# A change to a kernel

A Trainium2 kernel in raw Bass. Each change is traced through the code before it is run; then its result is given, and at the end why.

## The inputs

From the reference program:

~~~python
kernel_name = 'mk_adaln_ffn_d1_seqx_r2_1dd338'
~~~

The reference program's inputs, by name, type and shape:

~~~text
x: float32 [4, 1024, 512]
cond_512: float32 [4, 256]
L0_cond_W: float32 [1536, 512]
L0_cond_b: float32 [512]
L0_ffn_w1: float32 [2048, 512]
L0_ffn_b1: float32 [2048]
L0_ffn_w2: float32 [512, 2048]
L0_ffn_b2: float32 [512]
~~~

## The kernel

This version passes the check below. Parts that the changes do not touch are left out, as marked.

~~~python
from contextlib import ExitStack
import concourse.bass as bass
from concourse import mybir
ALU = mybir.AluOpType
ACT = mybir.ActivationFunctionType
AX = mybir.AxisListType
F32 = mybir.dt.float32
F32R = mybir.dt.float32r
BF16 = mybir.dt.bfloat16
I32 = mybir.dt.int32
I16 = mybir.dt.int16
I8 = mybir.dt.int8
U8 = mybir.dt.uint8
P = 128
TB = 512
EPS = 1e-8
LOWEST = -3.0e38
INT_EDGE = 2.0 ** 31
BANKS = 8
CONDB_AT, B1_AT = 64, 128
def adaln_quantized_ffn(nc, x, cond, cond_w, cond_b, w1, b1, w2, b2, out):
    B, S, D = x.shape
    C = cond.shape[1]
    F = w1.shape[0]
    T = B * S
    NB = T // TB
    KD = D // P
    FT = F // P
    TJ = TB // P
    KC = 2 * KD
    CK = C // P
    Q = P // 4
    SLOTS = NB // 2
    FQ = FT // 4
    WC = 4 * D
    HB = FT * TB
    assert S == 2 * TB and D == TB and F == WC and NB == 2 * B == 2 * KD and NB % 4 == 0
    x_blocks = x.rearrange("b s d -> (b s) d").rearrange("(n p j) d -> n p (j d)", p=P, j=TJ)
    out_blocks = out.rearrange("b s d -> (b s) d").rearrange("(n p j) d -> n p (j d)", p=P, j=TJ)
    cw_rows = cond_w.rearrange("(k p) o -> p k o", p=P)
    w1_chunks = w1.rearrange("(c j p) d -> c p j d", p=P, j=4)
    w2_chunks = w2.rearrange("(c p) f -> c p f", p=P)
    spill = nc.dram_tensor("hidden_spill", [SLOTS, P, HB], F32, kind="Internal").ap()
    with ExitStack() as ctx:
        def sb(name, shape, dt=F32, stack=ctx):
            return stack.enter_context(nc.sbuf_tensor(name, shape, dt))
        def sem(name):
            return ctx.enter_context(nc.semaphore(name))
        ident = sb("ident", [P, P])
        ident_bf = sb("ident_bf", [P, P], BF16)
        ones_row = sb("ones_row", [1, P])
        fold = sb("fold", [P, B])
        condb_col = sb("condb_col", [P, KD])
        b1_col = sb("b1_col", [P, FT])
# ... lines 55 to 63 left out
        wmax = sb("wmax", [P, 2, 4])
# ... lines 65 to 82 left out
        pool_r = sb("pool_r", [P, NB * 1024])
        pool_q = sb("pool_q", [P, 2 * WC])
        with ExitStack() as first:
            x_in = sb("x_in", [P, 2, TJ, D], F32, first)
            x_hi = sb("x_hi", [P, 2, KD, TB], F32R, first)
            x_lo = sb("x_lo", [P, 2, KD, TB], F32R, first)
            cw_hi = sb("cw_hi", [P, KD, D], F32R, first)
            cw_lo = sb("cw_lo", [P, KD, D], F32R, first)
        hidden = sb("hidden", [P, SLOTS * HB])
        raw = hidden[:, 2 * HB:4 * HB]
        cw_in = pool_r[:, 0:KD * D].rearrange("p (k o) -> p k o", k=KD)
        cw_rest = pool_r[:, KD * D:3 * KD * D].rearrange("p (k o) -> p k o", k=KC)
        w_steps = pool_r[:, 3 * KD * D:3 * KD * D + WC // 4].bitcast(I8)
        w_bf = pool_r[:, 3 * KD * D + WC // 4:3 * KD * D + WC // 4 + WC // 2].bitcast(BF16)
        rows = pool_r[:, 15 * WC // 4:4 * WC]
        cond_rows = rows[0:B, 0:C].rearrange("b (k p) -> b k p", k=CK)
        condb_rows = rows[0:KD, C:C + P]
        b1_rows = rows[0:FT, C + P:C + 2 * P]
        bias_in = rows[:, 0:(KD + CK) * Q].rearrange("p (k q) -> p k q", q=Q)
        act_q = pool_r[:, :].bitcast(BF16)
        x_res = pool_r
        w_in = pool_q[:, :].rearrange("p (b c) -> p b c", b=2)
# ... lines 105 to 109 left out
        bank = [ctx.enter_context(nc.psum_tensor(f"bank{i}", [P, 512], F32)) for i in range(BANKS)]
        XT = bank[0:4]
        REL = bank[4:6]
        WT = [bank[6][:, :].bitcast(BF16), bank[7][:, :].bitcast(BF16)]
        x0_landed = sem("x0_landed")
        x_landed = [sem("x_landed0"), sem("x_landed1")]
        cw_landed = [sem(f"cw_landed{k}") for k in range(KD)]
        rest_landed = sem("rest_landed")
        rows_landed = sem("rows_landed")
        b2_landed = sem("b2_landed")
        w_landed = [sem("w_landed0"), sem("w_landed1")]
        zeroed = sem("zeroed")
        ident_ready = sem("ident_ready")
        dve_step = sem("dve_step")
        cols_turned = sem("cols_turned")
        cw_hi_ready = sem("cw_hi_ready")
        cw_lo_ready = sem("cw_lo_ready")
        x_turned = sem("x_turned")
        hi_ready = sem("hi_ready")
        lo_ready = sem("lo_ready")
        rel_done = sem("rel_done")
        rel_taken = sem("rel_taken")
# ... lines 132 to 136 left out
        w_taken = sem("w_taken")
# ... lines 138 to 154 left out
        xres_landed = [sem("xres_landed0"), sem("xres_landed1")]
# ... lines 156 to 162 left out
        stored = [sem("stored0"), sem("stored1")]
# ... lines 164 to 166 left out
        @block.sync
        def _(sp):
            def load_x(n, par):
                sp.dma_start(x_in[:, par, :, :].rearrange("p j d -> p (j d)"),
                             x_blocks[bass.ds(n, 1), :, :].rearrange("a p c -> (a p) c")
                             ).then_inc(x_landed[par], 16)
            def load_w(chunks, n, par):
                dst = w_in[:, par, :]
                src = chunks[bass.ds(n, 1)]
                if chunks is w1_chunks:
                    dst = dst.rearrange("p (j d) -> p j d", j=4)
                    src = src.rearrange("a p j d -> (a p) j d")
                else:
                    src = src.rearrange("a p f -> (a p) f")
                sp.dma_start(dst, src).then_inc(w_landed[par], 16)
            def load_half(h, landed):
                half = slice(h * TJ // 2, (h + 1) * TJ // 2)
                sp.dma_start(x_in[:, 0, half, :].rearrange("p j d -> p (j d)"),
                             x_blocks[0, :, half.start * D:half.stop * D]).then_inc(landed, 16)
            def load_cw(chunks):
                for k in chunks:
                    sp.dma_start(cw_in[:, k, :], cw_rows[:, k, :]).then_inc(cw_landed[k], 16)
            load_half(0, x0_landed)
            load_cw(range(KD // 2))
            load_half(1, x_landed[0])
            sp.dma_start(cond_rows, cond.rearrange("b (k p) -> b k p", p=P)).then_inc(rows_landed, 16)
            sp.dma_start(condb_rows, cond_b.rearrange("(k p) -> k p", p=P)).then_inc(rows_landed, 16)
            sp.dma_start(b1_rows, b1.rearrange("(k p) -> k p", p=P)).then_inc(rows_landed, 16)
            load_cw(range(KD // 2, KD))
            load_x(1, 1)
            load_w(w1_chunks, 0, 0)
            load_w(w1_chunks, 1, 1)
# ... lines 199 to 201 left out
            for n in range(2):
                sp.wait_ge(x_turned, KD * (n + 1))
                load_x(n + 2, n)
                sp.wait_ge(w_steps_ready, 4 * (n + 1))
                load_w(w1_chunks, n + 2, n)
            sp.dma_start(cw_rest, cw_rows[:, KD:3 * KD, :]).then_inc(rest_landed, 16)
            sp.dma_start(b2_b[:, :], b2.partition_broadcast(P)).then_inc(b2_landed, 16)
            with sp.Fori(1, 3) as it:
                for par in range(2):
# ... lines 211 to 215 left out
            with sp.Fori(0, SLOTS // 2) as it:
                for par in range(2):
                    n = 2 * it + par
                    sp.wait_ge(spilled[par], 16 + 16 * FQ * it)
                    for q in range(FQ):
                        sp.wait_ge(h_taken, BANKS + FT * n + 4 * (q + 1))
                        sp.dma_start(
                            spill[bass.ds(n, 1), :, q * 4 * TB:(q + 1) * 4 * TB].rearrange("a p c -> (a p) c"),
                            hidden[:, bass.ds(n * HB + q * 4 * TB, 4 * TB)]).then_inc(spilled[par], 16)
            for i in range(SLOTS):
                sp.wait_ge(h_done, FT * (2 * i + 2))
                sp.wait_ge(xres_landed[i % 2], 16 * (i // 2))
                sp.dma_start(x_res[:, i * WC:(i + 1) * WC], x_blocks[i + SLOTS]).then_inc(xres_landed[i % 2], 16)
            for par in range(2):
                sp.wait_ge(spilled[par], 16 + 16 * FQ * SLOTS // 2)
            def reload(n, it, par):
                sp.wait_ge(reloaded[par], 16 + 16 * FQ * it)
                for q in range(FQ):
                    sp.wait_ge(hid_ready, 2 + FQ * n + q + 1)
                    sp.dma_start(
                        hidden[:, bass.ds(n * HB + q * 4 * TB, 4 * TB)],
                        spill[bass.ds(n, 1), :, q * 4 * TB:(q + 1) * 4 * TB].rearrange("a p c -> (a p) c")
                    ).then_inc(reloaded[par], 16)
            def store(n, slot, blk, par):
                sp.wait_ge(y_taken, 2 + n + 1)
                sp.dma_start(out_blocks[bass.ds(blk, 1), :, :].rearrange("a p c -> (a p) c"),
                             x_res[:, bass.ds(slot * WC, WC)]).then_inc(stored[par], 16)
            with sp.Fori(0, SLOTS // 2) as it:
                for par in range(2):
                    reload(2 * it + par, it, par)
                for par in range(2):
                    n = 2 * it + par
                    store(n, n, n + SLOTS, par)
                    sp.wait_ge(stored[par], 16 * (it + 1))
                    sp.wait_ge(xres_landed[par], 16 * (SLOTS // 2 + it))
                    sp.dma_start(x_res[:, bass.ds(n * WC, WC)],
                                 x_blocks[bass.ds(n, 1), :, :].rearrange("a p c -> (a p) c")
                                 ).then_inc(xres_landed[par], 16)
            for n in range(SLOTS - 1):
                store(n + SLOTS, n, n, n % 2)
            n = SLOTS - 1
            for i, (j, _, cols) in enumerate(last_pieces):
                sp.wait_ge(y_taken, 2 + NB - 1 + i + 1)
                sp.dma_start(out_blocks[n, :, j * D + cols.start:j * D + cols.stop],
                             x_res[:, n * WC + j * D + cols.start:n * WC + j * D + cols.stop]
                             ).then_inc(stored[1], 16)
            sp.wait_ge(stored[0], 16 * SLOTS)
            sp.wait_ge(stored[1], 16 * (SLOTS - 1 + len(last_pieces)))
        @block.gpsimd
        def _(pool):
            pool.memset(ident[:, :], 0.0).then_inc(zeroed, 1)
            pool.memset(ident_bf[:, :], 0.0).then_inc(zeroed, 1)
            pool.wait_ge(zeroed, 2)
            for m in (ident, ident_bf):
                pool.affine_select(out=m[:, :], in_=m[:, :], compare_op=ALU.not_equal, fill=1.0, base=0,
                                   pattern=[[-1, P]], channel_multiplier=1).then_inc(ident_ready, 1)
        @block.tensor
        def _(pe):
            pe.sem_inc(w_turned, 1)
            pe.wait_ge(ident_ready, 2)
            def keep_warm(products, moving, free_bank):
                for _ in range(products):
                    pe.matmul(free_bank[:, 0:moving.shape[-1]], ident_bf[:, :], moving, start=True, stop=True)
            def turn_x(n, it, par):
                pe.wait_ge(x_landed[par], 16 * (it + 1))
                for k in range(KD):
                    pe.wait_ge(lo_ready, KD * (n - 1) + k + 1)
                    for j in range(TJ):
                        mm = pe.transpose(XT[k][:, j * P:(j + 1) * P], x_in[:, par, j, k * P:(k + 1) * P],
                                          ident[:, :])
                    mm.then_inc(x_turned, 1)
            def relation(n, par, ot):
                pe.wait_ge(rel_taken, KD * n + ot + 1)
                for k in range(KD):
                    if ot == 0:
                        pe.wait_ge(lo_ready, KD * n + k + 1)
                        pe.wait_ge(cw_lo_ready, k + 1)
                    for m, (w, v) in enumerate(((cw_hi, x_hi), (cw_hi, x_lo), (cw_lo, x_hi))):
                        mm = pe.matmul(REL[ot % 2][:, :], w[:, k, ot * P:(ot + 1) * P], v[:, par, k, :],
                                       start=(k == 0 and m == 0), stop=(k == KD - 1 and m == 2))
                mm.then_inc(rel_done, 1)
            def turn_w(n, half):
                if half == 0:
                    pe.wait_ge(w_bf_ready, 1 + n + 1)
                pe.wait_ge(w_taken, 1 + 2 * n + half)
                for t in range(8):
                    c = (8 * half + t) * P
                    mm = pe.transpose(WT[half][:, t * P:(t + 1) * P], w_bf[:, c:c + P], ident_bf[:, :])
                mm.then_inc(w_turned, 1)
            for h, landed in enumerate((x0_landed, x_landed[0])):
                keep_warm((20, 9)[h], ident_bf[:, :], REL[0])
                pe.wait_ge(landed, 16)
                for k in range(KD):
                    for j in range(h * TJ // 2, (h + 1) * TJ // 2):
                        mm = pe.transpose(XT[k][:, j * P:(j + 1) * P], x_in[:, 0, j, k * P:(k + 1) * P],
                                          ident[:, :])
                    if h == 1:
                        mm.then_inc(x_turned, 1)
            pe.wait_ge(rows_landed, 48)
            turned = bank[7]
            for k in range(CK):
                pe.transpose(turned[:, k * B:(k + 1) * B], cond_rows[:, k, :], ident[0:B, 0:B])
            pe.transpose(turned[:, CONDB_AT:CONDB_AT + KD], condb_rows, ident[0:KD, 0:KD])
            pe.transpose(turned[:, B1_AT:B1_AT + FT], b1_rows, ident[0:FT, 0:FT]).then_inc(cols_turned, 1)
            with pe.Fori(0, NB // 2 - 1) as it:
                for par in range(2):
                    n = 2 * it + par
                    relation(n, par, 0)
                    turn_x(n + 1, it + par, 1 - par)
                    for ot in range(1, KD):
                        relation(n, par, ot)
                    for half in range(2):
                        turn_w(n, half)
            n = NB - 2
            relation(n, 0, 0)
            turn_x(n + 1, NB // 2 - 1, 1)
            for ot in range(1, KD):
                relation(n, 0, ot)
            for half in range(2):
                turn_w(n, half)
            pe.wait_ge(mean_ready, 2)
            pe.wait_ge(lo_ready, KD * (NB - 1) + 1)
            pe.wait_ge(rest_landed, 16)
            for k in range(KC):
                v = bias_in[:, k if k < KD else KD + (k - KD) % CK, :]
                mm = pe.matmul(XT[0][(k % 4) * Q:(k % 4 + 1) * Q, :], v, cw_rest[:, k, :],
# ... lines 342 to 354 left out
            def spread_peak(count, moving, free_bank):
                pe.wait_ge(top_ready, count)
                pe.transpose(XT[0][0:1, 0:P], col[:, :], ident[:, :]).then_inc(top_turned, 1)
                keep_warm(2, moving, free_bank)
                pe.wait_ge(peak_ready, count)
                pe.matmul(XT[1][:, 0:1], ones_row[:, :], peak[:, :], start=True, stop=True
                          ).then_inc(peak_spread, 1)
            for half in range(2):
                turn_w(n, half)
            pe.wait_ge(rel_taken, 2 + NB * KD - 1)
            keep_warm(1, w1_t[:, 0, 0:TB], bank[4])
            spread_peak(1, w1_t[:, 0, 0:TB], bank[4])
            pe.wait_ge(sw_ready, NB)
# ... lines 368 to 374 left out
            def product1(n, ft):
                pe.wait_ge(h_taken, FT * n + ft + 1)
                for k in range(KD):
                    mm = pe.matmul(bank[ft % BANKS][:, :], w1_t[:, k, ft * P:(ft + 1) * P],
                                   act_q[:, bass.ds(n * (KD * TB) + k * TB, TB)],
                                   start=(k == 0), stop=(k == KD - 1))
                mm.then_inc(h_done, 1)
# ... lines 382 to 401 left out
            def product2(n, par, tiles, first=False):
                for ft in range(FT):
                    if first and ft < 4:
                        pe.wait_ge(first_hid_ready, ft + 1)
                    elif ft % 4 == 0:
                        pe.wait_ge(hid_ready, 2 + FQ * n + ft // 4 + 1)
                    for j in tiles:
                        mm = pe.matmul(bank[TJ * par + j][:, :], hid_q[par][:, ft, j * P:(j + 1) * P],
                                       w2_t[:, ft, :], start=(ft == 0), stop=(ft == FT - 1))
                mm.then_inc(y_done, 1)
# ... lines 412 to 431 left out
        def _(act):
            def take_hi(n, par, chunks=range(KD)):
                for k in chunks:
                    act.wait_ge(x_turned, KD * n + k + 1)
                    act.activation(x_hi[:, par, k, :], XT[k][:, :], ACT.Copy,
                                   accum_out=xsum[:, bass.ds(n * KD + k, 1)]).then_inc(hi_ready, 1)
            def quantize_w(n, par, w2_rows):
                act.wait_ge(winv_ready, n + 1)
                act.wait_ge(w_bf_ready, 1 + n)
                for j in range(4):
                    s = 0 if w2_rows else j
                    act.activation(w_steps[:, j * D:(j + 1) * D], w_in[:, par, j * D:(j + 1) * D], ACT.Copy,
                                   scale=winv[:, par, s:s + 1]).then_inc(w_steps_ready, 1)
            def take_w1(n, half):
                act.wait_ge(w_turned, 1 + 2 * n + half + 1)
                for j in range(2):
                    ft = 4 * n + 2 * half + j
                    ins = act.activation(
                        w1_t[:, :, bass.ds(ft * P, P)],
                        WT[half][:, j * KD * P:(j + 1) * KD * P].rearrange("p (k f) -> p k f", k=KD), ACT.Copy)
                ins.then_inc(w_taken, 1)
            def take_w2(n, half):
                act.wait_ge(w_turned, 1 + 2 * n + half + 1)
                act.activation(w2_t[:, 8 * half:8 * half + 8, bass.ds((n - KD) * P, P)],
                               WT[half][:, :].rearrange("p (f d) -> p f d", f=8), ACT.Copy
                               ).then_inc(w_taken, 1)
            act.sem_inc(act_q_ready, 2)
            act.sem_inc(act_steps_ready, SLOTS + 1)
            def take_cw(k):
                act.wait_ge(cw_landed[k], 16)
                act.activation(cw_hi[:, k, :], cw_in[:, k, :], ACT.Copy).then_inc(cw_hi_ready, 1)
            for k in range(KD // 2):
                take_cw(k)
            take_hi(0, 0, range(KD // 2))
            for k in range(KD // 2, KD):
                take_cw(k)
                take_hi(0, 0, [k])
            with act.Fori(0, KD // 2) as it:
# ... lines 470 to 485 left out
            def quantize_act(n, b):
                act.wait_ge(act_q_ready, 1 + n)
                for k in range(KD):
                    ins = act.activation(act_steps[:, k * TB:(k + 1) * TB],
                                         raw[:, bass.ds((n * KD + k) * TB, TB)], ACT.Identity,
                                         scale=s_in_inv[:, 0:1], bias=bias1_inv[:, k, bass.ds(b, 1)])
                ins.then_inc(act_steps_ready, 1)
                act.wait_ge(act_steps_ready, SLOTS + 1 + n + 1)
                act.activation(act_q[:, bass.ds(n * (KD * TB), KD * TB)], act_steps, ACT.Copy
                               ).then_inc(act_q_ready, 1)
# ... lines 496 to 499 left out
            def quantize_hidden(n, slot, q):
                act.wait_ge(hid_ready, FQ * n + q + 1)
                for f in range(4):
                    ft = 4 * q + f
                    ins = act.activation(steps[:, q % 2, f, :], hidden[:, bass.ds(slot * HB + ft * TB, TB)],
                                         ACT.Copy, scale=s_quant[:, ft:ft + 1])
                ins.then_inc(steps_ready, 1)
# ... lines 507 to 522 left out
        def _(dve):
            done = [0]
            def step(ins):
                done[0] += 1
                ins.then_inc(dve_step, 1)
                dve.wait_ge(dve_step, done[0])
            def mark(ins):
                done[0] += 1
                ins.then_inc(dve_step, 1)
                return done[0]
            def take_lo(n, par, chunks=range(KD)):
                for k in chunks:
                    dve.wait_ge(hi_ready, KD * n + k + 1)
                    dve.tensor_tensor(x_lo[:, par, k, :], XT[k][:, :], x_hi[:, par, k, :].bitcast(F32),
                                      ALU.subtract).then_inc(lo_ready, 1)
            def take_relation(n, ot):
                dve.wait_ge(rel_done, KD * n + ot + 1)
                dve.tensor_scalar(raw[:, bass.ds((n * KD + ot) * TB, TB)], REL[ot % 2][:, :], 1.0, None,
                                  ALU.mult, ALU.max, accum_out=raw_max[:, bass.ds(n * KD + ot, 1)]
                                  ).then_inc(rel_taken, 1)
            def scale_w(n, it, par, w2_rows):
                base = done[0] + 2 * n
                cols = 1 if w2_rows else 4
                dve.wait_ge(w_landed[par], 16 * (it + 1))
                dve.tensor_reduce(wmax[:, par, 0:cols], w_in[:, par, :].rearrange("p (j d) -> p j d", j=cols),
                                  AX.X, ALU.max, apply_absolute_value=True).then_inc(dve_step, 1)
                dve.wait_ge(dve_step, base + 1)
                dve.tensor_scalar(wmax[:, par, 0:cols], wmax[:, par, 0:cols], EPS, 1.0 / 127.0, ALU.max, ALU.mult
                                  ).then_inc(dve_step, 1)
                dve.wait_ge(dve_step, base + 2)
                dve.tensor_copy(sw2[:, bass.ds(n - KD, 1)] if w2_rows else sw1[:, bass.ds(4 * n, 4)],
                                wmax[:, par, 0:cols]).then_inc(sw_ready, 1)
                dve.reciprocal(winv[:, par, 0:cols], wmax[:, par, 0:cols]).then_inc(winv_ready, 1)
            def cast_w(n):
                dve.wait_ge(w_steps_ready, 4 * (n + 1))
                dve.wait_ge(w_turned, 1 + 2 * n)
                dve.tensor_copy(w_bf, w_steps).then_inc(w_bf_ready, 1)
            step(dve.memset(ones_row[:, :], 1.0))
            step(dve.memset(hmax[:, :], LOWEST))
            step(dve.memset(raw_max[:, :], LOWEST))
            dve.sem_inc(rel_taken, 2)
            dve.sem_inc(w_bf_ready, 1)
            def take_cw_lo(k):
                dve.wait_ge(cw_landed[k], 16)
                dve.wait_ge(cw_hi_ready, k + 1)
                dve.tensor_tensor(cw_lo[:, k, :], cw_in[:, k, :], cw_hi[:, k, :].bitcast(F32), ALU.subtract
                                  ).then_inc(cw_lo_ready, 1)
            for k in range(KD // 2):
                take_cw_lo(k)
            take_lo(0, 0, range(KD // 2))
            for k in range(KD // 2, KD):
                take_cw_lo(k)
                take_lo(0, 0, [k])
            dve.wait_ge(ident_ready, 1)
            step(dve.tensor_reduce(fold[:, :], ident[:, :].rearrange("p (g q) -> p q g", q=Q)[:, 0:B, :],
                                   AX.X, ALU.add))
            dve.wait_ge(cols_turned, 1)
            step(dve.memset(rows[:, 0:(KD + CK) * Q], 0.0))
            step(dve.tensor_copy(bias_in[:, KD:KD + CK, 0:B],
                                 bank[7][:, 0:CK * B].rearrange("p (k b) -> p k b", k=CK)))
            step(dve.tensor_copy(condb_col[:, :], bank[7][:, CONDB_AT:CONDB_AT + KD]))
            dve.tensor_copy(b1_col[:, :], bank[7][:, B1_AT:B1_AT + FT]).then_inc(w_taken, 2)
            def phase1_block(n, it, par, w2_rows, last, means=False):
                if last:
                    scale_w(n, it, par, w2_rows)
                    dve.wait_ge(bias_done, 1)
                    dve.tensor_copy(bias_parts, XT[0][:, :]).then_inc(parts_ready, 1)
                    take_relation(n, 0)
                else:
                    take_relation(n, 0)
                    scale_w(n, it, par, w2_rows)
                    take_lo(n + 1, 1 - par, range(KD - 1))
                take_relation(n, 1)
                if not last:
                    take_lo(n + 1, 1 - par, [KD - 1])
                if last:
                    cast_w(n)
                    done[0] += 2 * NB
                    dve.wait_ge(bias_done, 2)
                    for k in range(KD):
                        ins = dve.tensor_scalar(bias1[:, k, :], XT[3][:, k * B:(k + 1) * B],
                                                condb_col[:, k:k + 1], None, ALU.add)
                    step(ins)
                take_relation(n, 2)
                if not last:
                    cast_w(n)
                if last:
                    dve.wait_ge(rel_taken, 2 + NB * KD - 1)
                    step(dve.tensor_tensor(top1[:, :, :], by_batch[:, 0], by_batch[:, 1], ALU.max))
                    step(dve.tensor_tensor(top1[:, :, :], top1[:, :, :],
                                           bias1[:, :, :].rearrange("p k b -> p b k"), ALU.add))
                    step(dve.tensor_reduce(col[:, :], top1[:, :, :], AX.XY, ALU.max))
                elif means:
                    halves = xsum[:, :].rearrange("p (b h k) -> p h k b", h=2, k=KD)
                    dve.wait_ge(hi_ready, NB * KD)
                    dve.tensor_tensor(bias_in[:, 0:KD, 0:B], halves[:, 0], halves[:, 1], ALU.add
                                      ).then_inc(mean_ready, 1)
                    dve.wait_ge(mean_ready, 1)
                    dve.tensor_scalar(bias_in[:, 0:KD, 0:B], bias_in[:, 0:KD, 0:B], 1.0 / S, None, ALU.mult
                                      ).then_inc(mean_ready, 1)
                take_relation(n, 3)
            by_batch = raw_max[:, :].rearrange("p (b h k) -> p h b k", h=2, k=KD)
            with dve.Fori(0, KD // 2) as it:
                for par in range(2):
                    phase1_block(2 * it + par, it, par, False, False)
            for n in range(KD, NB - 1):
                phase1_block(n, n // 2, n % 2, True, False, means=(n == NB - 2))
            phase1_block(NB - 1, NB // 2 - 1, 1, True, True)
            def scale_of(count, scale, inverse):
                dve.wait_ge(top_turned, count)
                row = XT[0][0:1, 0:P]
                dve.tensor_scalar(row, row, 1.0 / 255.0, EPS / 255.0, ALU.mult, ALU.max, accum_out=peak[:, :]
                                  ).then_inc(peak_ready, 1)
                dve.wait_ge(peak_spread, count)
                inverted = mark(dve.reciprocal(inverse[:, :], XT[1][:, 0:1]))
                copied = mark(dve.tensor_copy(scale[:, :], XT[1][:, 0:1]))
                return inverted, copied
            n = NB - 1
            dve.wait_ge(rel_taken, 2 + NB * KD)
            dve.tensor_scalar(col[:, :], raw_max[:, NB * KD - 1:NB * KD], bias1[:, KD - 1, B - 1:B], col[:, 0:1],
                              ALU.add, ALU.max).then_inc(top_ready, 1)
            _, copied = scale_of(1, s_in, s_in_inv)
            dve.wait_ge(dve_step, copied)
# ... lines 646 to 655 left out
            def rounded(value, as_int, kept):
                step(dve.tensor_copy(as_int, value))
                step(dve.tensor_scalar(kept, value, -INT_EDGE, INT_EDGE, ALU.max, ALU.min))
                step(dve.tensor_tensor(value, value, kept, ALU.subtract))
                step(dve.tensor_tensor(value, value, as_int, ALU.add))
# ... lines 661 to 664 left out
            def take_h(n, slot, spill_wait):
                if spill_wait is None:
                    dve.wait_ge(act_steps_ready, 1 + SLOTS * slot)
                else:
                    dve.wait_ge(*spill_wait)
                dve.wait_ge(h_taken, BANKS + FT * n)
                for ft in range(FT):
                    dve.wait_ge(h_done, FT * n + ft + 1)
                    dve.tensor_scalar(hidden[:, bass.ds(slot * HB + ft * TB, TB)], bank[ft % BANKS][:, :],
                                      qb1[:, ft:ft + 1], hmax[:, ft:ft + 1], ALU.add, ALU.max,
                                      accum_out=hmax[:, ft:ft + 1]).then_inc(h_taken, 1)
# ... lines 676 to 694 left out
            def cast_hidden(n, q, par):
                dve.wait_ge(steps_ready, FQ * n + q + 1)
                if q == 0:
                    dve.wait_ge(y_done, n)
                dve.tensor_scalar(hid_q[par][:, 4 * q:4 * q + 4, :], steps[:, q % 2, :, :], 0.0, 255.0,
                                  ALU.max, ALU.min).then_inc(hid_ready, 1)
            last_x = (SLOTS - 1) * WC
            def finish_last():
                for i, (j, y_bank, cols) in enumerate(last_pieces):
                    y, xs = y_bank[:, cols], x_res[:, last_x + j * D + cols.start:last_x + j * D + cols.stop]
                    dve.wait_ge(y_done, NB - 1 + 2 + i)
                    step(dve.tensor_tensor(y, y, s2_b[:, cols], ALU.mult))
                    dve.tensor_tensor(xs, xs, y, ALU.add).then_inc(y_taken, 1)
# ... lines 708 to 760 left out
_INS = ['x', 'cond_512', 'L0_cond_W', 'L0_cond_b', 'L0_ffn_w1', 'L0_ffn_b1', 'L0_ffn_w2', 'L0_ffn_b2']
def kernel(**inputs):
# ... lines 763 to 768 left out
    for name in _INS:
        a = _np.ascontiguousarray(inputs[name])
        arrays[f"in_{name}_dram"] = a
        args.append(nc.dram_tensor(f"in_{name}_dram", a.shape, _mybir.dt.from_np(a.dtype), kind="ExternalInput").ap())
    shape = inputs['x'].shape
    args.append(nc.dram_tensor("out_dram", shape, _mybir.dt.float32, kind="ExternalOutput").ap())
# ... lines 775 to 778 left out
~~~

## The check

Each version is built for the chip and then run in the instruction-level simulator with its race detector on. The run must end, and the outputs must be finite and agree with the reference within bounds. A version can fail by a data race, a semaphore race, a deadlock, NaN or inf, wrong values, a read of memory that it has not written, or a refusal by the build. The simulator fills memory that was never written with NaN and refuses most reads of bytes that still belong to an earlier tile. The race detector takes semaphore waits and drains, with what follows from them, as order. Queue order serves between TensorE's matmuls and transposes, except in the row-tile case below; on another engine it does not order a compute instruction's write after an earlier compute instruction's read, whatever the distance. It also counts as data races, when nothing orders them, two engines on one PSUM bank and 32-partition quadrant, reads included; two matmuls from different row tiles of one tiling mode into one bank and quadrant; and two Pool instructions in which different Q7 cores both read or both write the same 16 partitions, the cores being counted from each operand's start partition. A wait on an engine's compute instruction covers its earlier compute instructions. Most reads of SBUF or PSUM bytes last written under another tensor's name are refused, padding included.

## Change 1, to the kernel above

~~~diff
--- before.py
+++ after.py
@@ -35,8 +35,14 @@
     WC = 4 * D
     HB = FT * TB
     assert S == 2 * TB and D == TB and F == WC and NB == 2 * B == 2 * KD and NB % 4 == 0
-    x_blocks = x.rearrange("b s d -> (b s) d").rearrange("(n p j) d -> n p (j d)", p=P, j=TJ)
-    out_blocks = out.rearrange("b s d -> (b s) d").rearrange("(n p j) d -> n p (j d)", p=P, j=TJ)
+    R = 32
+    CG = P // R
+    TQ = TB // R
+    assert CG == KD and KD * R == P
+    x_blocks = x.rearrange("b s d -> (b s) d").rearrange("(n j p) d -> n p j d", p=P, j=TJ)
+    x_squares = x.rearrange("b s d -> (b s) d").rearrange("(n q i) (c e) -> n c i q e", q=TQ, i=R, c=CG)
+    out_blocks = out.rearrange("b s d -> (b s) d").rearrange("(n j p) d -> n p j d", p=P, j=TJ)
+    cw_turned = cond_w.rearrange("(g c k r) o -> g c r k o", c=CG, k=KD, r=R)
     cw_rows = cond_w.rearrange("(k p) o -> p k o", p=P)
     w1_chunks = w1.rearrange("(c j p) d -> c p j d", p=P, j=4)
     w2_chunks = w2.rearrange("(c p) f -> c p f", p=P)
@@ -83,7 +89,7 @@
         pool_r = sb("pool_r", [P, NB * 1024])
         pool_q = sb("pool_q", [P, 2 * WC])
         with ExitStack() as first:
-            x_in = sb("x_in", [P, 2, TJ, D], F32, first)
+            x_in = sb("x_in", [P, 2, TJ * D], F32, first)
             x_hi = sb("x_hi", [P, 2, KD, TB], F32R, first)
             x_lo = sb("x_lo", [P, 2, KD, TB], F32R, first)
             cw_hi = sb("cw_hi", [P, KD, D], F32R, first)
@@ -111,9 +117,8 @@
         XT = bank[0:4]
         REL = bank[4:6]
         WT = [bank[6][:, :].bitcast(BF16), bank[7][:, :].bitcast(BF16)]
-        x0_landed = sem("x0_landed")
         x_landed = [sem("x_landed0"), sem("x_landed1")]
-        cw_landed = [sem(f"cw_landed{k}") for k in range(KD)]
+        cw_landed = [sem("cw_landed0"), sem("cw_landed1")]
         rest_landed = sem("rest_landed")
         rows_landed = sem("rows_landed")
         b2_landed = sem("b2_landed")
@@ -167,9 +172,10 @@
         @block.sync
         def _(sp):
             def load_x(n, par):
-                sp.dma_start(x_in[:, par, :, :].rearrange("p j d -> p (j d)"),
-                             x_blocks[bass.ds(n, 1), :, :].rearrange("a p c -> (a p) c")
-                             ).then_inc(x_landed[par], 16)
+                for c in range(CG):
+                    sp.dma_start(x_in[c * R:(c + 1) * R, par, :].rearrange("i (q e) -> i q e", q=TQ),
+                                 x_squares[bass.ds(n, 1), c, :, :, :].rearrange("a i q e -> (a i) q e")
+                                 ).then_inc(x_landed[par], 16)
             def load_w(chunks, n, par):
                 dst = w_in[:, par, :]
                 src = chunks[bass.ds(n, 1)]
@@ -179,20 +185,10 @@
                 else:
                     src = src.rearrange("a p f -> (a p) f")
                 sp.dma_start(dst, src).then_inc(w_landed[par], 16)
-            def load_half(h, landed):
-                half = slice(h * TJ // 2, (h + 1) * TJ // 2)
-                sp.dma_start(x_in[:, 0, half, :].rearrange("p j d -> p (j d)"),
-                             x_blocks[0, :, half.start * D:half.stop * D]).then_inc(landed, 16)
-            def load_cw(chunks):
-                for k in chunks:
-                    sp.dma_start(cw_in[:, k, :], cw_rows[:, k, :]).then_inc(cw_landed[k], 16)
-            load_half(0, x0_landed)
-            load_cw(range(KD // 2))
-            load_half(1, x_landed[0])
+            load_x(0, 0)
             sp.dma_start(cond_rows, cond.rearrange("b (k p) -> b k p", p=P)).then_inc(rows_landed, 16)
             sp.dma_start(condb_rows, cond_b.rearrange("(k p) -> k p", p=P)).then_inc(rows_landed, 16)
             sp.dma_start(b1_rows, b1.rearrange("(k p) -> k p", p=P)).then_inc(rows_landed, 16)
-            load_cw(range(KD // 2, KD))
             load_x(1, 1)
             load_w(w1_chunks, 0, 0)
             load_w(w1_chunks, 1, 1)
@@ -204,7 +200,9 @@
                 load_x(n + 2, n)
                 sp.wait_ge(w_steps_ready, 4 * (n + 1))
                 load_w(w1_chunks, n + 2, n)
-            sp.dma_start(cw_rest, cw_rows[:, KD:3 * KD, :]).then_inc(rest_landed, 16)
+            for c in range(CG):
+                sp.dma_start(cw_rest[c * R:(c + 1) * R, 0:KD, :], cw_turned[1, c]).then_inc(rest_landed, 16)
+            sp.dma_start(cw_rest[:, KD:KC, :], cw_rows[:, 2 * KD:3 * KD, :]).then_inc(rest_landed, 16)
             sp.dma_start(b2_b[:, :], b2.partition_broadcast(P)).then_inc(b2_landed, 16)
             with sp.Fori(1, 3) as it:
                 for par in range(2):
@@ -225,7 +223,7 @@
             for i in range(SLOTS):
                 sp.wait_ge(h_done, FT * (2 * i + 2))
                 sp.wait_ge(xres_landed[i % 2], 16 * (i // 2))
-                sp.dma_start(x_res[:, i * WC:(i + 1) * WC], x_blocks[i + SLOTS]).then_inc(xres_landed[i % 2], 16)
+                sp.dma_start(x_res[:, i * WC:(i + 1) * WC].rearrange("p (j d) -> p j d", d=D), x_blocks[i + SLOTS]).then_inc(xres_landed[i % 2], 16)
             for par in range(2):
                 sp.wait_ge(spilled[par], 16 + 16 * FQ * SLOTS // 2)
             def reload(n, it, par):
@@ -238,8 +236,9 @@
                     ).then_inc(reloaded[par], 16)
             def store(n, slot, blk, par):
                 sp.wait_ge(y_taken, 2 + n + 1)
-                sp.dma_start(out_blocks[bass.ds(blk, 1), :, :].rearrange("a p c -> (a p) c"),
-                             x_res[:, bass.ds(slot * WC, WC)]).then_inc(stored[par], 16)
+                sp.dma_start(out_blocks[bass.ds(blk, 1), :, :, :].rearrange("a p j d -> (a p) j d"),
+                             x_res[:, bass.ds(slot * WC, WC)].rearrange("p (j d) -> p j d", d=D)
+                             ).then_inc(stored[par], 16)
             with sp.Fori(0, SLOTS // 2) as it:
                 for par in range(2):
                     reload(2 * it + par, it, par)
@@ -248,15 +247,15 @@
                     store(n, n, n + SLOTS, par)
                     sp.wait_ge(stored[par], 16 * (it + 1))
                     sp.wait_ge(xres_landed[par], 16 * (SLOTS // 2 + it))
-                    sp.dma_start(x_res[:, bass.ds(n * WC, WC)],
-                                 x_blocks[bass.ds(n, 1), :, :].rearrange("a p c -> (a p) c")
+                    sp.dma_start(x_res[:, bass.ds(n * WC, WC)].rearrange("p (j d) -> p j d", d=D),
+                                 x_blocks[bass.ds(n, 1), :, :, :].rearrange("a p j d -> (a p) j d")
                                  ).then_inc(xres_landed[par], 16)
             for n in range(SLOTS - 1):
                 store(n + SLOTS, n, n, n % 2)
             n = SLOTS - 1
             for i, (j, _, cols) in enumerate(last_pieces):
                 sp.wait_ge(y_taken, 2 + NB - 1 + i + 1)
-                sp.dma_start(out_blocks[n, :, j * D + cols.start:j * D + cols.stop],
+                sp.dma_start(out_blocks[n, :, j, cols],
                              x_res[:, n * WC + j * D + cols.start:n * WC + j * D + cols.stop]
                              ).then_inc(stored[1], 16)
             sp.wait_ge(stored[0], 16 * SLOTS)
@@ -276,16 +275,8 @@
             def keep_warm(products, moving, free_bank):
                 for _ in range(products):
                     pe.matmul(free_bank[:, 0:moving.shape[-1]], ident_bf[:, :], moving, start=True, stop=True)
-            def turn_x(n, it, par):
-                pe.wait_ge(x_landed[par], 16 * (it + 1))
-                for k in range(KD):
-                    pe.wait_ge(lo_ready, KD * (n - 1) + k + 1)
-                    for j in range(TJ):
-                        mm = pe.transpose(XT[k][:, j * P:(j + 1) * P], x_in[:, par, j, k * P:(k + 1) * P],
-                                          ident[:, :])
-                    mm.then_inc(x_turned, 1)
-            def relation(n, par, ot):
-                pe.wait_ge(rel_taken, KD * n + ot + 1)
+            def relation(n, par, ot, taken=None):
+                pe.wait_ge(rel_taken, KD * n + ot - 1 if taken is None else taken)
                 for k in range(KD):
                     if ot == 0:
                         pe.wait_ge(lo_ready, KD * n + k + 1)
@@ -302,40 +293,50 @@
                     c = (8 * half + t) * P
                     mm = pe.transpose(WT[half][:, t * P:(t + 1) * P], w_bf[:, c:c + P], ident_bf[:, :])
                 mm.then_inc(w_turned, 1)
-            for h, landed in enumerate((x0_landed, x_landed[0])):
-                keep_warm((20, 9)[h], ident_bf[:, :], REL[0])
-                pe.wait_ge(landed, 16)
+            def relation_by_depth():
                 for k in range(KD):
-                    for j in range(h * TJ // 2, (h + 1) * TJ // 2):
-                        mm = pe.transpose(XT[k][:, j * P:(j + 1) * P], x_in[:, 0, j, k * P:(k + 1) * P],
-                                          ident[:, :])
-                    if h == 1:
-                        mm.then_inc(x_turned, 1)
-            pe.wait_ge(rows_landed, 48)
-            turned = bank[7]
-            for k in range(CK):
-                pe.transpose(turned[:, k * B:(k + 1) * B], cond_rows[:, k, :], ident[0:B, 0:B])
-            pe.transpose(turned[:, CONDB_AT:CONDB_AT + KD], condb_rows, ident[0:KD, 0:KD])
-            pe.transpose(turned[:, B1_AT:B1_AT + FT], b1_rows, ident[0:FT, 0:FT]).then_inc(cols_turned, 1)
-            with pe.Fori(0, NB // 2 - 1) as it:
+                    pe.wait_ge(lo_ready, k + 1)
+                    pe.wait_ge(cw_lo_ready, k + 1)
+                    for ot in range(KD):
+                        for m, (w, v) in enumerate(((cw_hi, x_hi), (cw_hi, x_lo), (cw_lo, x_hi))):
+                            mm = pe.matmul(bank[4 + ot][:, :], w[:, k, ot * P:(ot + 1) * P], v[:, 0, k, :],
+                                           start=(k == 0 and m == 0), stop=(k == KD - 1 and m == 2))
+                        if k == KD - 1:
+                            mm.then_inc(rel_done, 1)
+            def turn_columns():
+                turned = bank[7]
+                pe.wait_ge(rows_landed, 48)
+                pe.wait_ge(rel_taken, KD)
+                for k in range(CK):
+                    pe.transpose(turned[:, k * B:(k + 1) * B], cond_rows[:, k, :], ident[0:B, 0:B])
+                pe.transpose(turned[:, CONDB_AT:CONDB_AT + KD], condb_rows, ident[0:KD, 0:KD])
+                pe.transpose(turned[:, B1_AT:B1_AT + FT], b1_rows, ident[0:FT, 0:FT]).then_inc(cols_turned, 1)
+            keep_warm(50, ident_bf[:, :], REL[0])
+            relation_by_depth()
+            for ot in range(2):
+                relation(1, 1, ot, taken=ot + 1)
+            turn_columns()
+            for half in range(2):
+                turn_w(0, half)
+            for ot in range(2, KD):
+                relation(1, 1, ot)
+            for half in range(2):
+                turn_w(1, half)
+            with pe.Fori(1, NB // 2 - 1) as it:
                 for par in range(2):
                     n = 2 * it + par
-                    relation(n, par, 0)
-                    turn_x(n + 1, it + par, 1 - par)
-                    for ot in range(1, KD):
+                    for ot in range(KD):
                         relation(n, par, ot)
                     for half in range(2):
                         turn_w(n, half)
             n = NB - 2
-            relation(n, 0, 0)
-            turn_x(n + 1, NB // 2 - 1, 1)
-            for ot in range(1, KD):
+            for ot in range(KD):
                 relation(n, 0, ot)
             for half in range(2):
                 turn_w(n, half)
             pe.wait_ge(mean_ready, 2)
             pe.wait_ge(lo_ready, KD * (NB - 1) + 1)
-            pe.wait_ge(rest_landed, 16)
+            pe.wait_ge(rest_landed, 16 * (CG + 1))
             for k in range(KC):
                 v = bias_in[:, k if k < KD else KD + (k - KD) % CK, :]
                 mm = pe.matmul(XT[0][(k % 4) * Q:(k % 4 + 1) * Q, :], v, cw_rest[:, k, :],
@@ -361,7 +362,7 @@
                           ).then_inc(peak_spread, 1)
             for half in range(2):
                 turn_w(n, half)
-            pe.wait_ge(rel_taken, 2 + NB * KD - 1)
+            pe.wait_ge(rel_taken, NB * KD - 1)
             keep_warm(1, w1_t[:, 0, 0:TB], bank[4])
             spread_peak(1, w1_t[:, 0, 0:TB], bank[4])
             pe.wait_ge(sw_ready, NB)
@@ -457,13 +458,15 @@
                                ).then_inc(w_taken, 1)
             act.sem_inc(act_q_ready, 2)
             act.sem_inc(act_steps_ready, SLOTS + 1)
+            for h in range(2):
+                ks = slice(h * KD // 2, (h + 1) * KD // 2)
+                for c in range(CG):
+                    act.dma_start(cw_in[c * R:(c + 1) * R, ks, :], cw_turned[0, c, :, ks, :]
+                                  ).then_inc(cw_landed[h], 16)
             def take_cw(k):
-                act.wait_ge(cw_landed[k], 16)
+                act.wait_ge(cw_landed[k // 2], 16 * CG)
                 act.activation(cw_hi[:, k, :], cw_in[:, k, :], ACT.Copy).then_inc(cw_hi_ready, 1)
-            for k in range(KD // 2):
-                take_cw(k)
-            take_hi(0, 0, range(KD // 2))
-            for k in range(KD // 2, KD):
+            for k in range(KD):
                 take_cw(k)
                 take_hi(0, 0, [k])
             with act.Fori(0, KD // 2) as it:
@@ -535,9 +538,18 @@
                     dve.wait_ge(hi_ready, KD * n + k + 1)
                     dve.tensor_tensor(x_lo[:, par, k, :], XT[k][:, :], x_hi[:, par, k, :].bitcast(F32),
                                       ALU.subtract).then_inc(lo_ready, 1)
+            def turn_x(n, it, par, chunks=range(KD)):
+                dve.wait_ge(x_landed[par], 16 * CG * (it + 1))
+                squares = x_in[:, par, :].rearrange("p (q k r) -> p k q r", q=TQ, k=KD)
+                for k in chunks:
+                    if n > 0:
+                        dve.wait_ge(lo_ready, KD * (n - 1) + k + 1)
+                    dve.transpose(XT[k][:, :].rearrange("p (q i) -> p q i", i=R), squares[:, k, :, :]
+                                  ).then_inc(x_turned, 1)
             def take_relation(n, ot):
                 dve.wait_ge(rel_done, KD * n + ot + 1)
-                dve.tensor_scalar(raw[:, bass.ds((n * KD + ot) * TB, TB)], REL[ot % 2][:, :], 1.0, None,
+                y_bank = bank[4 + ot] if n == 0 else REL[ot % 2]
+                dve.tensor_scalar(raw[:, bass.ds((n * KD + ot) * TB, TB)], y_bank[:, :], 1.0, None,
                                   ALU.mult, ALU.max, accum_out=raw_max[:, bass.ds(n * KD + ot, 1)]
                                   ).then_inc(rel_taken, 1)
             def scale_w(n, it, par, w2_rows):
@@ -560,36 +572,44 @@
             step(dve.memset(ones_row[:, :], 1.0))
             step(dve.memset(hmax[:, :], LOWEST))
             step(dve.memset(raw_max[:, :], LOWEST))
-            dve.sem_inc(rel_taken, 2)
             dve.sem_inc(w_bf_ready, 1)
             def take_cw_lo(k):
-                dve.wait_ge(cw_landed[k], 16)
+                dve.wait_ge(cw_landed[k // 2], 16 * CG)
                 dve.wait_ge(cw_hi_ready, k + 1)
                 dve.tensor_tensor(cw_lo[:, k, :], cw_in[:, k, :], cw_hi[:, k, :].bitcast(F32), ALU.subtract
                                   ).then_inc(cw_lo_ready, 1)
-            for k in range(KD // 2):
-                take_cw_lo(k)
-            take_lo(0, 0, range(KD // 2))
-            for k in range(KD // 2, KD):
+            turn_x(0, 0, 0, [0, 1])
+            for k in range(KD):
                 take_cw_lo(k)
                 take_lo(0, 0, [k])
-            dve.wait_ge(ident_ready, 1)
-            step(dve.tensor_reduce(fold[:, :], ident[:, :].rearrange("p (g q) -> p q g", q=Q)[:, 0:B, :],
-                                   AX.X, ALU.add))
-            dve.wait_ge(cols_turned, 1)
-            step(dve.memset(rows[:, 0:(KD + CK) * Q], 0.0))
-            step(dve.tensor_copy(bias_in[:, KD:KD + CK, 0:B],
-                                 bank[7][:, 0:CK * B].rearrange("p (k b) -> p k b", k=CK)))
-            step(dve.tensor_copy(condb_col[:, :], bank[7][:, CONDB_AT:CONDB_AT + KD]))
-            dve.tensor_copy(b1_col[:, :], bank[7][:, B1_AT:B1_AT + FT]).then_inc(w_taken, 2)
-            def phase1_block(n, it, par, w2_rows, last, means=False):
+                if k + 2 < KD:
+                    turn_x(0, 0, 0, [k + 2])
+            def take_columns():
+                dve.wait_ge(ident_ready, 1)
+                step(dve.tensor_reduce(fold[:, :], ident[:, :].rearrange("p (g q) -> p q g", q=Q)[:, 0:B, :],
+                                       AX.X, ALU.add))
+                dve.wait_ge(cols_turned, 1)
+                step(dve.memset(rows[:, 0:(KD + CK) * Q], 0.0))
+                step(dve.tensor_copy(bias_in[:, KD:KD + CK, 0:B],
+                                     bank[7][:, 0:CK * B].rearrange("p (k b) -> p k b", k=CK)))
+                step(dve.tensor_copy(condb_col[:, :], bank[7][:, CONDB_AT:CONDB_AT + KD]))
+                dve.tensor_copy(b1_col[:, :], bank[7][:, B1_AT:B1_AT + FT]).then_inc(w_taken, 2)
+            def phase1_block(n, it, par, w2_rows, last, means=False, first=False, columns=False):
                 if last:
                     scale_w(n, it, par, w2_rows)
                     dve.wait_ge(bias_done, 1)
                     dve.tensor_copy(bias_parts, XT[0][:, :]).then_inc(parts_ready, 1)
                     take_relation(n, 0)
+                elif first:
+                    turn_x(1, 0, 1)
+                    scale_w(n, it, par, w2_rows)
+                    take_lo(1, 1, range(KD - 1))
+                    take_relation(0, 0)
                 else:
+                    turn_x(n + 1, it + par, 1 - par)
                     take_relation(n, 0)
+                    if columns:
+                        take_columns()
                     scale_w(n, it, par, w2_rows)
                     take_lo(n + 1, 1 - par, range(KD - 1))
                 take_relation(n, 1)
@@ -607,7 +627,7 @@
                 if not last:
                     cast_w(n)
                 if last:
-                    dve.wait_ge(rel_taken, 2 + NB * KD - 1)
+                    dve.wait_ge(rel_taken, NB * KD - 1)
                     step(dve.tensor_tensor(top1[:, :, :], by_batch[:, 0], by_batch[:, 1], ALU.max))
                     step(dve.tensor_tensor(top1[:, :, :], top1[:, :, :],
                                            bias1[:, :, :].rearrange("p k b -> p b k"), ALU.add))
@@ -622,9 +642,8 @@
                                       ).then_inc(mean_ready, 1)
                 take_relation(n, 3)
             by_batch = raw_max[:, :].rearrange("p (b h k) -> p h b k", h=2, k=KD)
-            with dve.Fori(0, KD // 2) as it:
-                for par in range(2):
-                    phase1_block(2 * it + par, it, par, False, False)
+            for n in range(KD):
+                phase1_block(n, n // 2, n % 2, False, False, first=(n == 0), columns=(n == 1))
             for n in range(KD, NB - 1):
                 phase1_block(n, n // 2, n % 2, True, False, means=(n == NB - 2))
             phase1_block(NB - 1, NB // 2 - 1, 1, True, True)
@@ -638,7 +657,7 @@
                 copied = mark(dve.tensor_copy(scale[:, :], XT[1][:, 0:1]))
                 return inverted, copied
             n = NB - 1
-            dve.wait_ge(rel_taken, 2 + NB * KD)
+            dve.wait_ge(rel_taken, NB * KD)
             dve.tensor_scalar(col[:, :], raw_max[:, NB * KD - 1:NB * KD], bias1[:, KD - 1, B - 1:B], col[:, 0:1],
                               ALU.add, ALU.max).then_inc(top_ready, 1)
             _, copied = scale_of(1, s_in, s_in_inv)
~~~

### Trace

1. Hunks in order.
   - Constants R=32, CG=4, TQ=16; `x_blocks`/`out_blocks` become (n j p); new views `x_squares`, `cw_turned`.
   - `x_in` becomes [P, 2, 2048], the same bytes.
   - `x0_landed` is dropped; `cw_landed` has two semaphores, not four.
   - SP: `load_x` is four DMAs; the half loads and cond_w loads go; `cw_rest` takes five DMAs; the `x_res` loads and stores use the new views.
   - PE: `turn_x` is removed, `relation` counts shift, `relation_by_depth` uses banks 4-7, `turn_columns` moves after two products of block 1, and the `rel_taken` constants lose 2.
   - ACT: issues the cond_w DMAs.
   - DVE: `turn_x` by `dve.transpose` into XT; `take_relation` picks the bank; `sem_inc(rel_taken, 2)` is gone; `take_columns` moves into block 1; the loop over n<4 is unrolled.

2. Layout. Partition c*32+i of `x_in` holds, for each q, row n*512+q*32+i and columns c*128..c*128+127. `squares` splits e into k*32+r. A 32×32 block transpose puts feature c*128+k*32+r on partition c*32+r, and token q*32+i on column q*32+i. `cw_turned` "(g c k r) o" gives the same feature for partition c*32+r and chunk k. `cw_rest[..., 0:KD]` uses the same map for the means taken from `xsum`. Columns are now tokens in order, so column j*128+p is token j*128+p, matching "(n j p)" in x and out. Values agree.

3. Is `dve.transpose` legal here? Input is fp32 SBUF; output is fp32 PSUM [128, 16, 32] in one 2 KiB bank. The Trainium skill's PSUM page allows VectorE 4-byte writes to PSUM, and its VectorE page describes transposition in 32×32 blocks, which is what the layout needs. It does not say whether this builder takes a strided 3-D input, so a small doubt remains.

4. DMA counts. Each `load_x` adds 64 to `x_landed[par]`. `turn_x(0,0,0)` waits 64, `turn_x(1,0,1)` waits 64, `turn_x(2,1,0)` waits 128, `turn_x(7,3,1)` waits 256. `load_x(2, 0)` is held by `x_turned` 4, which follows the landing of load 0, so increments of two loads cannot mix. `cw_landed[0]` and `[1]` each get 4×16 and the waits ask 64. `rest_landed` gets 5×16 and the wait is 16*(CG+1)=80. All full counts.

5. XT banks. DVE writes XT[k] for n only after `lo_ready` KD*(n-1)+k+1; that subtraction waited on `hi_ready`, so ACT has read the bank too. ACT then waits `x_turned`, and DVE rereads after `hi_ready`. No two engines meet on one bank.

6. Who now keeps ACT from overwriting `x_hi[:, par]` while products of n-1 read it? Formerly the PE's own transposes did. Now `turn_x(n+1)` on DVE follows `take_relation(n-1, 3)`, which waited `rel_done` KD*n. For n=1, `turn_x(2)` comes after `rel_done` 4. ACT's wait on `x_turned` inherits that order, and DVE's `take_lo` has it directly.

7. REL counts. relation(n, ot) needs product KD*n+ot-2 taken, a count of KD*n+ot-1, which the new expression gives. relation(1, ot) for ot 0,1 reuses banks 4,5 after counts 1 and 2. Banks 6 and 7 are free at count 4, which `turn_columns` waits for, and `turn_w(0)` is behind it on PE. The final waits 31 and 32 match with the initial 2 removed.

8. Deadlock over the first blocks? DVE block 0 issues `turn_x(1)`, `scale_w(0)`, lo of block 1 for k 0..2, relation 0, relation 1, the last lo, relation 2, `cast_w(0)`, relation 3. The four `rel_done` need only lo of block 0. `cast_w(0)` needs ACT steps and the initial `w_turned` 1. Block 1: `turn_x(2)`, relation(1,0), then `cols_turned`, for which PE needs `rel_taken` 4 and `rows_landed` 48. `take_columns` supplies `w_taken` 2, and `turn_w(0)` runs. No printed wait closes a cycle. The ACT loop body is left out, so its order is not checked.

9. DVE step counting under the moved `take_columns`. `step` does `done[0] += 1`, increments `dve_step`, then waits `done[0]`. `scale_w` increments `dve_step` twice but leaves `done[0]` alone, compensating through `base = done[0] + 2 * n`. Before the change the column steps preceded every `scale_w`. What are the values now?
   - Three memsets: done=3, `dve_step`=3.
   - Block 0 `scale_w(0)`: base=3, waits 4 and 5; `dve_step` is 5 for certain, done is still 3.
   - Block 1, `take_columns`: the reduce into `fold` makes done=4 and waits 4, already true.
   - `step(dve.memset(rows[:, 0:(KD + CK) * Q], 0.0))`: done=5, waits 5, already true from `scale_w(0)`. Its own increment is the seventh.
   - `step(dve.tensor_copy(bias_in[:, KD:KD + CK, 0:B], ...))`: issued next; its own wait of 6 comes afterwards and is met by the reduce alone.

10. Do the memset and the copy overlap? `bias_in = rows[:, 0:(KD + CK) * Q]` viewed as (k q), so `bias_in[:, KD:KD+CK, 0:B]` is columns k*32..k*32+3 for k=4..7, inside the memset's 256 columns. Both write them. Between the two stands only `wait_ge(dve_step, 5)`, which does not cover the memset at increment 7. No drain or other semaphore lies between: `cols_turned` is waited before the memset. The check accepts waits and drains as order and lets queue order serve for TensorE only. The Trainium skill's VectorE page also says the per-op DRAIN is a start gap and not a visibility fence. Two writes to the same SBUF bytes are unordered.

11. Does the slip spread? After `take_columns` done=7 and `dve_step`=9; `scale_w(1)` has base 7+2=9, exact, and waits 10 and 11, which cover the memset and the copy before any later use. `done[0] += 2 * NB` in the last block restores the sum. Only the column steps are short, by 2. All increments to `dve_step` come from DVE in order, so this is a lost data order rather than a semaphore race.

12. Weighing. Layout, counts, PSUM turns and refills close. What stands is the memset of `rows` against the copy into `bias_in`, unordered on every schedule because the value 5 is already reached in block 0. A build refusal of the transpose is possible but less likely, and the simulator would probably still give right values. The forecast is a data race reported on `pool_r`.

Verdict before the run: it fails with a data race (chance of passing: 7 in 100).

### Result

The version failed with a data race.

~~~text
RaceCondition: Single-core race (core 0)
WRITE(pool_r) without proper synchronization with prior op WRITE(pool_r) which is DVE instruction #39, but this WRITE is only synchronized with DVE instructions through #32.
Prior Instruction I-2957 : DVE Memset wait:S[cols_turned]>=1 out=[dt.float32@pool_r_set+7680:[[8192, 128], [1, 192]]] mode=Const constant=0  update:S[dve_step]++1
Current Instruction I-2959 : DVE TensorCopy wait:S[dve_step]>=5 out=[dt.float32@pool_r_set+7808:[[8192, 128], [32, 2], [1, 4]]] in=[dt.float32@bank7_set:[[512, 128], [1, 8]]]  update:S[dve_step]++1
~~~

## Trying a fix

Steps 9 and 10 found this: Memset I-2957 makes `dve_step` 7, while TensorCopy I-2959 follows only `S[dve_step]>=5`. The offset 7808 lies inside its 192 columns from 7680. `take_columns` must count `scale_w(0)`'s two increments locally, since `base` adds them itself.

~~~diff
--- before.py
+++ after.py
@@ -586,4 +586,5 @@
                     turn_x(0, 0, 0, [k + 2])
             def take_columns():
+                done[0] += 2
                 dve.wait_ge(ident_ready, 1)
                 step(dve.tensor_reduce(fold[:, :], ident[:, :].rearrange("p (g q) -> p q g", q=Q)[:, 0:B, :],
@@ -595,4 +596,5 @@
                 step(dve.tensor_copy(condb_col[:, :], bank[7][:, CONDB_AT:CONDB_AT + KD]))
                 dve.tensor_copy(b1_col[:, :], bank[7][:, B1_AT:B1_AT + FT]).then_inc(w_taken, 2)
+                done[0] -= 2
             def phase1_block(n, it, par, w2_rows, last, means=False, first=False, columns=False):
                 if last:
~~~

The column steps now wait for 6, 7, 8 and 9, their own increments, so the copy into `bias_in` follows the memset. Subtracting 2 leaves `done[0]` at 7, and `scale_w(1)` still starts from base 9, so no later count moves. No wait asks for more than has been issued. The risk is a second fault past this point, in the left-out ACT loop or the later phases, that the early stop hid. Chance of passing: 83 in 100.

The patched version passed the check.

The pass confirms that counting the two increments inside `take_columns` orders the memset before the copy, and that nothing behind it fails the check; the patched version was not run on a chip. The patch cures the fault and gives up no part of the change. The two count lines were tried together, so neither is proven alone. A wait for `dve_step` 7 between the memset and the copy, put there without the two count lines, would order the pair too.

## Why change 1 failed

Two writes by DVE to the same bytes are ordered only by a wait or drain that covers the first; this rule comes from the check's text, and the message confirms it. Before the change the column steps preceded every `scale_w`, so the memset's wait asked for exactly its own increment.

Harm on a chip is not settled: the VectorE page measures stale same-engine reads after writes, and this pair is two writes.

The trace in hindsight. Step 9 decided it, with step 10 naming the pair; the message confirms both.

Step 10 is false in its sizes: "inside the memset's 256 columns" should be 192, since the message prints `[1, 192]`, that is (4 + 2) * 32 with CK = 2. Likewise "for k=4..7" should be k = 4 and 5, printed as `[32, 2]`. The overlap stands.

The doubt in step 3 about the builder taking the strided transpose is settled: the failing version was built and simulated, and the patched version keeps that line and passes. Step 8 left the ACT loop body unchecked; the patched version ran to its end, which settles the deadlock doubt for the simulator only. Its words "need only lo of block 0" leave out `cw_lo_ready`, on which `relation_by_depth` also waits; DVE issues those subtractions before block 0, so no cycle follows.

To carry over. When counted steps move past code that raises the same semaphore outside the counter, recompute each wait's value against the increments already made, and check that it reaches the increment of the instruction it should cover.
